# A change to a kernel

A Trainium2 kernel in raw Bass. Each change is traced through the code before it is run; then its result is given, and at the end why.

## The inputs

From the reference program:

~~~python
kernel_name = 'mk_sandwich_d1_jaxref_r8_65a3ac'
~~~

The reference program's inputs, by name, type and shape:

~~~text
L0_attn_x: float32 [8, 512, 128]
L0_attn_Wq: float32 [128, 128]
L0_attn_bq: float32 [128]
L0_attn_Wk: float32 [128, 128]
L0_attn_bk: float32 [128]
L0_attn_Wv: float32 [128, 128]
L0_attn_bv: float32 [128]
L0_attn_Wo: float32 [128, 128]
L0_attn_bo: float32 [128]
L0_attn_attn_scale: float32 [1]
L0_ffn_gate_w: float32 [16, 128]
L0_ffn_gate_b: float32 [16]
L0_ffn_We1: float32 [16, 128, 64]
L0_ffn_be1: float32 [16, 64]
L0_ffn_We2: float32 [16, 64, 128]
L0_ffn_be2: float32 [16, 128]
L0_ffn_We3: float32 [16, 128, 64]
L0_ffn_be3: float32 [16, 64]
L0_ffn_ws1: float32 [128, 128]
L0_ffn_bs1: float32 [128]
L0_ffn_ws2: float32 [128, 128]
L0_ffn_bs2: float32 [128]
L0_ffn_ws3: float32 [128, 128]
L0_ffn_bs3: float32 [128]
~~~

## The kernel

This version passes the check below. Parts that the changes do not touch are left out, as marked.

~~~python
from contextlib import ExitStack
import numpy as np
import concourse.bass as bass
from concourse import mybir
F32 = mybir.dt.float32
F32R = mybir.dt.float32r
BF16 = mybir.dt.bfloat16
ALU = mybir.AluOpType
ACT = mybir.ActivationFunctionType
AX = mybir.AxisListType
P = 128
B, T, C = 8, 512, 128
NT = T // P
# ... lines 14 to 33 left out
USES = ["xT", "otr0", "otr1", "otr2", "q", "otr3", "k", "onT", "oproj", "v", "xfT", "logits"]
TAIL = ("otr0", "otr1", "otr2", "otr3", "onT", "oproj", "xfT", "logits")
STAGE = ("xT", "q", "k", "v")
FIRST_USES = [u for u in USES if u not in TAIL]
LAST_USES = [u for u in USES if u not in STAGE]
# ... lines 39 to 41 left out
def use_number(b, name):
    if b is None:
        return STAGE.index(name)
    after_prologue = len(STAGE)
    after_first = after_prologue + len(FIRST_USES)
    if isinstance(b, int) and b == 0:
        return after_prologue + FIRST_USES.index(name)
    if isinstance(b, int) and b == B - 1:
        return after_first + len(USES) * (B - 2) + LAST_USES.index(name)
    if isinstance(b, int) and b == B:
        return after_first + len(USES) * (B - 2) + len(LAST_USES) + TAIL.index(name)
    return b * len(USES) + (after_first - len(USES) + USES.index(name))
# ... lines 54 to 65 left out
def shape_constants():
# ... lines 67 to 71 left out
    for p in range(NP - 1):
        for col in range(P):
            for half in range(2):
                c[half * E + 2 * p + col // INTER, SEL + p * P + col] = 1.0
# ... lines 76 to 80 left out
def block_kernel(nc, x, w_attn, cols, w13, w2, b13, gate_w, rows, be2, const, out):
    ctx = ExitStack()
    with ctx:
        def sb(name, shape, dt=F32):
            return ctx.enter_context(nc.sbuf_tensor(name, shape, dt))
        def sem(name):
            return ctx.enter_context(nc.semaphore(name))
# ... lines 88 to 92 left out
        wa = sb("wa", [P, 4, C])
# ... lines 94 to 98 left out
        col = sb("col", [P, 6])
        b13c = sb("b13c", [P, 2, NP])
        row = sb("row", [P, C + E])
        be = sb("be", [2 * E, C])
# ... lines 103 to 107 left out
        w2_lo = sb("w2_lo", [P, NP, C], F32R)
        halfneg = sb("halfneg", [P, NT])
        pt = sb("pt", [P, NT, HG, T])
        km = sb("km", [P, G, HG, T], F32R)
        qd = sb("qd", [P, G, T], F32R)
        vaug = sb("vaug", [P, NT, H, VW])
# ... lines 114 to 120 stand in the diff
        shift = sb("shift", [P, NT, 2 * HG])
        o_raw = sb("o_raw", [P, G, T])
        rsum = sb("rsum", [P, NT, H])
        oT_hi = sb("oT_hi", [P, T], F32R)
        oT_lo = sb("oT_lo", [P, T], F32R)
        bst = sb("bst", [P, 4, NT, 6])
# ... lines 127 to 129 left out
        xfT_hi = [sb(f"xfT_hi{i}", [P, T], F32R) for i in range(2)]
        xfT_lo = [sb(f"xfT_lo{i}", [P, T], F32R) for i in range(2)]
        xfT_kept = nc.dram_tensor("xfT_kept", [2, P, B * T], F32, kind="Internal").ap()
        xfs_hi = sb("xfs_hi", [P, T], F32R)
        xfs_lo = sb("xfs_lo", [P, T], F32R)
        lraw = sb("lraw", [P, NT, E])
        lmax = sb("lmax", [P, NT])
        after = sb("after", [P, 5, T])
        on, att, attn_n, xf = (after[:, i, :].rearrange("p (t c) -> p t c", t=NT) for i in range(4))
# ... lines 139 to 146 left out
        y_n = ptf[:, 10, :].rearrange("p (t c) -> p t c", t=NT)
        out_sb = ptf[:, 11, :].rearrange("p (t c) -> p t c", t=NT)
        kmf = km[:, :, :, :].rearrange("p g j t -> p (g j) t")
        h_hi = [kmf[:, i, :] for i in range(3)]
        h_lo = [kmf[:, 3 + i, :] for i in range(3)]
        cT = [kmf[0:2 * E, 6 + i, :] for i in range(2)]
# ... lines 153 to 159 stand in the diff
        ps_b = [ctx.enter_context(nc.psum_tensor(f"ps_b{i}", [P, 512], F32)) for i in range(2)]
        ps_o = ctx.enter_context(nc.psum_tensor("ps_o", [P, 512], F32))
        ps_m = ctx.enter_context(nc.psum_tensor("ps_m", [P, 512], F32))
        ps_h1 = [ps_a[0][:, 512 * i:512 * i + 512] for i in range(2)]
        ps_h3 = [ps_a[1][:, 512 * i:512 * i + 512] for i in range(2)]
        ps_c = ps_b
        first_banks = [ps_m[:, :], ps_a[0][:, 0:512], ps_a[1][:, 0:512], ps_o[:, :]]
        ps_y = ps_o
        x_first, x_rest = sem("x_first"), sem("x_rest")
        const_in, wattn_in, w_in = sem("const_in"), sem("wattn_in"), sem("w_in")
        attn_weights, small_hi = sem("attn_weights"), sem("small_hi")
        weights_hi, weights_lo = sem("weights_hi"), sem("weights_lo")
        operands_cleared, ones_placed, half_set = sem("operands_cleared"), sem("ones_placed"), sem("half_set")
        scores_ready, maxes_done = sem("scores_ready"), sem("maxes_done")
        shift_hi, shift_split = sem("shift_hi"), sem("shift_split")
        shift_in_psum, shift_placed = sem("shift_in_psum"), sem("shift_placed")
        st_ready, exps_done, masks_done = sem("st_ready"), sem("exps_done"), sem("masks_done")
        pv_done, o_evacuated = sem("pv_done"), sem("o_evacuated")
        misc_ready, misc_evacuated = sem("misc_ready"), sem("misc_evacuated")
        xT_hi, onT_hi, xfT_hi_done = sem("xT_hi"), sem("onT_hi"), sem("xfT_hi_done")
        stats = [sem(f"stats{i}") for i in range(4)]
        moments = [sem(f"moments{i}") for i in range(4)]
        eps_added = [sem(f"eps_added{i}") for i in range(4)]
        rstds = [sem(f"rstds{i}") for i in range(4)]
# ... lines 184 to 190 stand in the diff
        h_hi_done, h_split, down_done = sem("h_hi_done"), sem("h_split"), sem("down_done")
        y_evacuated, yT_ready, y_normed = sem("y_evacuated"), sem("yT_ready"), sem("y_normed")
        router_step, cT_in_psum, cT_ready = sem("router_step"), sem("cT_in_psum"), sem("cT_ready")
        xf_saved, combine_ready, comb_hi, km_zeroed = sem("xf_saved"), sem("combine_ready"), sem("comb_hi"), sem("km_zeroed")
# ... lines 195 to 200 stand in the diff
        def batch_of(b, width):
            return bass.ds(b * width, width) if not isinstance(b, int) else slice(b * width, (b + 1) * width)
        def third(part):
            if part == 0:
                hi, lo = (w[:, :, :].rearrange("p b c -> p (b c)") for w in (w2_hi, w2_lo))
                return hi, lo, w2_raw
            hi, lo = (w[:, part - 1, :, :].rearrange("p b c -> p (b c)") for w in (w13_hi, w13_lo))
            return hi, lo, w13_raw[:, NP * P * (part - 1):NP * P * part]
        x_dram = x.rearrange("(n p) c -> p n c", p=P)
        out_dram = out.rearrange("(n p) c -> p n c", p=P)
        @block.sync
        def _(sp):
# ... lines 213 to 221 stand in the diff
            sp.dma_start(b13c[:, :, :], b13).then_inc(const_in, 16)
            sp.dma_start(xall[:, NT:, :], x_dram[:, NT:, :]).then_inc(x_rest, 16)
            sp.dma_start(w2_raw, w2).then_inc(w_in, 16)
# ... lines 225 to 234 stand in the diff
                             qk_split[rows_of * g:rows_of * (g + 1), 0, :, :].bitcast(F32)).then_inc(kq_in[g], 16)
# ... lines 236 to 242 stand in the diff
                    sp.dma_start(km[2 * D * j:2 * D * (j + 1), g, j, :].bitcast(F32),
                                 qk_split[own, 1, 0, :].bitcast(F32).unsqueeze(1).broadcast_to([D, 2, T])
                                 ).then_inc(kq_in[g], 16)
                    sp.dma_start(km[2 * rows_of + D * j:2 * rows_of + D * (j + 1), g, j, :].bitcast(F32),
                                 qk_split[own, 1, 1, :].bitcast(F32)).then_inc(kq_in[g], 16)
            for g in range(G):
                place_group(0, g)
            def save_xf(b, number):
                sp.wait_ge(misc_evacuated, number + 1)
                sp.dma_start(xfT_kept[0, :, batch_of(b, T)], xfs_hi[:, :].bitcast(F32)).then_inc(xf_saved, 16)
                sp.dma_start(xfT_kept[1, :, batch_of(b, T)], xfs_lo[:, :].bitcast(F32)).then_inc(xf_saved, 16)
            def load_xf(b, parity):
                if not (isinstance(b, int) and b < 2):
                    sp.wait_ge(h3_ready, (b - 1) * NP)
                sp.dma_start(xfT_hi[parity][:, :].bitcast(F32), xfT_kept[0, :, batch_of(b, T)]).then_inc(xf_in[parity], 16)
                sp.dma_start(xfT_lo[parity][:, :].bitcast(F32), xfT_kept[1, :, batch_of(b, T)]).then_inc(xf_in[parity], 16)
            def store_out(b):
                sp.wait_ge(out_ready, b + 1)
                sp.dma_start(out_dram[:, batch_of(b, NT), :], out_sb).then_inc(stored, 16)
            for g in range(G):
                place_group(1, g)
            with sp.Fori(1, B - 1) as b:
                for g in range(G):
                    place_group(b + 1, g)
                save_xf(b - 1, use_number(b, "xfT"))
            sp.wait_ge(xf_saved, 32 * (B - 2) + 1)
            load_xf(0, 0)
            load_xf(1, 1)
            save_xf(B - 2, use_number(LAST, "xfT"))
            load_xf(2, 0)
            save_xf(LAST, use_number(B, "xfT"))
            sp.wait_ge(xf_saved, 32 * B + 1)
            with sp.Fori(0, B // 2 - 2) as i:
# ... lines 276 to 283 left out
            sp.wait_ge(stored, 16 * B + 1)
        @block.tensor
        def _(pe):
            ident = cst[:, IDENT:IDENT + P]
            def claim_misc(number):
                if isinstance(number, int) and number < len(STAGE):
                    return first_banks[number]
                pe.wait_ge(misc_evacuated, number)
                return ps_m[:, :]
# ... lines 293 to 296 left out
            def transpose_tiles(number, src):
                claim_misc(number)
                for t in range(NT):
                    last = nc.tensor.transpose(ps_m[:, P * t:P * t + P], src[:, t, :], ident)
                last.then_inc(misc_ready, 1)
            def project_T(number, which):
                bank = claim_misc(number)
                three_pass(bank, wa_hi[:, which, :], wa_lo[:, which, :], xnT_hi[:, :], xnT_lo[:, :]
                           ).then_inc(misc_ready, 1)
            def project_tokens(number, which, src_hi, src_lo):
                bank = claim_misc(number)
                for t in range(NT):
                    s = slice(P * t, P * t + P)
                    last = three_pass(bank[:, s], src_hi[:, s], src_lo[:, s], wa_hi[:, which, :], wa_lo[:, which, :])
                last.then_inc(misc_ready, 1)
            def scores(b, g, u):
# ... lines 313 to 318 left out
                width = T - P * t
                pitch = 512 if width > 256 else width
                a = ps_a[u % 2]
                per_bank = T // pitch
                heads_of = [heads[i:i + per_bank] for i in range(0, len(heads), per_bank)]
                banks = [a[:, T * i:T * i + len(js) * pitch].rearrange("p (j k) -> p j k", k=pitch)
                         for i, js in enumerate(heads_of)]
                for bank, js in zip(banks, heads_of):
                    nc.tensor.matmul(bank[:, :, 0:width], qd[0:ROWS, g, P * t:P * t + P],
                                     km[0:ROWS, g, js[0]:js[-1] + 1, P * t:T], start=True, stop=False)
# ... lines 329 to 357 left out
            def values(b, g, k):
                n = b * G + g
                if k == NT - 1:
                    pe.wait_ge(v_placed, n + 1)
# ... lines 362 to 365 left out
                for j in range(HG):
                    last = nc.tensor.matmul(ps_o[32 * j:32 * j + VW, 0:width], vaug[:, k, HG * g + j, :],
                                            pt[:, k, j, T - width:T], start=k == NT - 1, stop=k == 0)
                last.then_inc(pv_done, 1)
            def o_transposes(b, t, number):
                if t == 0:
                    pe.wait_ge(o_evacuated, b * G + G)
                claim_misc(number)
                for g in range(G):
                    last = nc.tensor.transpose(ps_m[:, P * g:P * g + P], o_raw[:, g, P * t:P * t + P], ident)
                last.then_inc(misc_ready, 1)
            def logits(b, number):
                claim_misc(number)
                for t in range(NT):
                    hi, lo = xfs_hi[:, P * t:P * t + P], xfs_lo[:, P * t:P * t + P]
                    nc.tensor.matmul(ps_m[:, 2 * E * t:2 * E * (t + 1)], hi,
                                     gw_split[:, :, :].rearrange("p a e -> p (a e)"), start=True, stop=False)
                    last = nc.tensor.matmul(ps_m[:, 2 * E * t:2 * E * t + E], lo, gw_hi, start=False, stop=True)
                last.then_inc(misc_ready, 1)
            def iteration(b, tail, stage):
                def use(name):
                    return use_number(b, name)
                for g in range(G):
# ... lines 389 to 398 left out
                    if g == 0 and stage:
                        pe.wait_ge(xn_ready, b + 2)
                        transpose_tiles(use("xT"), xn)
                    if g == 1 and stage:
                        project_T(use("q"), 0)
                    if g == 2 and tail:
                        project_tokens(use("oproj"), 3, oT_hi, oT_lo)
# ... lines 406 to 413 left out
                    scores_ahead(2)
                    if has_before:
                        values(*before, 0)
                    if g == 1 and tail:
                        o_transposes(b - 1, 3, use("otr3"))
# ... lines 419 to 429 stand in the diff
                        shift_rows(*follower(b, g, stage))
                    if g == 0 and tail:
                        o_transposes(b - 1, 1, use("otr1"))
                    if g == 1 and tail:
                        transpose_tiles(use("onT"), on)
                    if g == 2 and stage:
                        project_tokens(use("v"), 2, xnT_hi, xnT_lo)
                    if g == 3 and tail:
                        pe.wait_ge(xf_ready, b)
                        transpose_tiles(use("xfT"), xf)
                    scores_T(b, g, 8)
                    scores_ahead(5)
                    scores_T(b, g, 9)
                    if g == 0 and tail:
                        o_transposes(b - 1, 2, use("otr2"))
# ... lines 445 to 451 stand in the diff
            pe.wait_ge(misc_evacuated, 1)
            project_T(use_number(None, "q"), 0)
            project_T(use_number(None, "k"), 1)
            project_tokens(use_number(None, "v"), 2, xnT_hi, xnT_lo)
            pe.wait_ge(small_hi, 3)
            pe.wait_ge(misc_evacuated, len(STAGE))
# ... lines 458 to 502 left out
            def y_transposes(b):
                pe.wait_ge(y_evacuated, b + 1)
                pe.wait_ge(cT_ready, min(b + 3, B) if isinstance(b, int) else b + 3)
                for t in range(NT):
                    last = nc.tensor.transpose(ps_m[:, P * t:P * t + P], y_sb[:, P * t:P * t + P], ident)
                last.then_inc(yT_ready, 1)
            def c_transposes(b):
                pe.wait_ge(combine_ready, b + 1)
                for t in range(NT):
                    last = nc.tensor.transpose(ps_m[0:2 * E, P * t:P * t + P], comb[:, t, :], ident)
                last.then_inc(cT_in_psum, 1)
            def rest_of_last(b, p):
                if (b, p) in ((0, 0), (0, 1), (0, 3), (0, 4)):
                    t = ((0, 0), (0, 1), (0, 3), (0, 4)).index((b, p))
                    pe.wait_ge(cT_ready, 1 if t < 2 else 2)
                    o_transposes(LAST, t, use_number(B, f"otr{t}"))
                if (b, p) == (0, 6):
                    transpose_tiles(use_number(B, "onT"), on)
                if (b, p) == (0, 8):
                    project_tokens(use_number(B, "oproj"), 3, oT_hi, oT_lo)
                if (b, p) == (1, 7):
                    pe.wait_ge(y_normed, 1)
                    pe.wait_ge(xf_ready, B)
                    transpose_tiles(use_number(B, "xfT"), xf)
                if (b, p) == (1, 8):
                    logits(LAST, use_number(B, "logits"))
            def last_misc_before_c(b):
                return {0: use_number(LAST, "logits"), 1: use_number(B, "otr1"), 2: use_number(B, "oproj"),
                        3: use_number(B, "logits")}[b]
            def expert_batch(b, parity):
                for p in range(NP):
                    unit(b, p, (parity + p) % 2, not (isinstance(b, int) and b == 0) or p >= 2)
                    if isinstance(b, int) and b == 0 and p == 0:
                        for k in (3, 2, 1, 0):
                            values(LAST, G - 1, k)
                        logits(LAST - 1, use_number(LAST, "logits"))
# ... lines 539 to 559 left out
            expert_batch(LAST, 1)
            down(B - 1, NP - 2, (B - 1 + NP - 2) % 2)
            down(B - 1, NP - 1, (B - 1 + NP - 1) % 2)
            y_transposes(B - 1)
        @block.scalar
        def _(act):
# ... lines 566 to 582 stand in the diff
                act.wait_ge(misc_ready, number + 1)
                nc.scalar.activation(vraw[:, :, :].rearrange("p t c -> p (t c)"), bank_of(number), ACT.Identity
                                     ).then_inc(misc_evacuated, 1)
            def place_shift(b, g):
                act.wait_ge(shift_in_psum, b * G + (g + 1))
                nc.scalar.activation(qd[ROWS:ROWS_SHIFTED, g, :], ps_b[0][0:2 * HG, :], ACT.Identity
                                     ).then_inc(shift_placed, 1)
            def exponentials(b, g, v):
# ... lines 591 to 597 left out
                nc.scalar.activation(pt[:, k, heads[0]:heads[0] + len(heads), T - width:T], src, ACT.Exp
                                     ).then_inc(exps_done, 1)
            def evacuate_o(b, g):
                act.wait_ge(pv_done, (b * G + g) * NT + NT)
                nc.scalar.activation(o_raw[:, g, :], ps_o[:, :], ACT.Identity).then_inc(o_evacuated, 1)
# ... lines 603 to 606 left out
            def split_experts(part):
                if part == 0:
                    act.wait_ge(w_in, 32)
                    for dst, src in ((gw_hi, gw[:, :]), (be_hi[:, :], be[:, :])):
                        nc.scalar.activation(dst, src, ACT.Identity).then_inc(weights_hi, 1)
                    nc.scalar.activation(sel[:, :], cst[0:2 * E, SEL:TRI], ACT.Identity).then_inc(weights_hi, 1)
                dst, _, src = third(part)
                nc.scalar.activation(dst, src, ACT.Identity).then_inc(weights_hi, 1)
            def iteration(b, tail, stage):
                def use(name):
                    return use_number(b, name)
                for g in range(G):
                    before = (b, g - 1) if g else (b - 1, G - 1)
                    for v in range(NV):
# ... lines 621 to 625 left out
                        if v == 0 and g == 0 and stage:
                            split_hi(use("xT"), xnT_hi[:, :], 0.0, xT_hi)
                        if v == 0 and g == 1 and stage:
                            read_qk(b + 1, use("q"), 0)
                        if v == 4 and g == 1 and not tail:
                            act.wait_ge(weights_lo, 3)
                        if v == 4 and (tail or g):
                            if tail and g == 1:
                                act.wait_ge(misc_ready, use("otr3") + 1)
                            evacuate_o(*before)
                        if v == 5 and g == 1 and stage:
                            read_qk(b + 1, use("k"), 1)
                        if v == 7 and g == 1 and tail:
                            split_hi(use("onT"), oT_hi[:, :], col[:, 2:3], onT_hi)
                        if v == 7 and g == 2 and stage:
                            read_v(b + 1, use("v"))
                        if v == 7 and g == 3 and tail:
                            act.wait_ge(xf_saved, (b - 1) * 32 + 1)
# ... lines 644 to 652 stand in the diff
            split_hi(use_number(None, "xT"), xnT_hi[:, :], 0.0, xT_hi)
# ... lines 654 to 659 stand in the diff
            with act.Fori(1, B - 1) as b:
                iteration(b, tail=True, stage=True)
            iteration(B - 1, tail=True, stage=False)
            def silu_tile(b, p, par):
                q = b * NP + p
                act.wait_ge(h1_ready, q + 1)
                if not (isinstance(q, int) and q < 3):
                    act.wait_ge(h_done, q - 2)
                nc.scalar.activation(silu[p % 3], ps_h1[par], ACT.Silu, bias=b13c[:, 0, p:p + 1]).then_inc(silu_done, 1)
            def hidden_hi(b, p):
# ... lines 670 to 673 left out
                nc.scalar.activation(h_hi[p % 3], hbuf[p % 3], ACT.Identity).then_inc(h_hi_done, 1)
            def evacuate_y(b):
                act.wait_ge(down_done, b * NP + NP)
                nc.scalar.activation(y_sb, ps_y[:, :], ACT.Identity, bias=col[:, 3:4]).then_inc(y_evacuated, 1)
            def evacuate_c(b, parity):
# ... lines 679 to 681 left out
                nc.scalar.activation(cT[parity], ps_m[0:2 * E, :], ACT.Identity).then_inc(cT_ready, 1)
            def rest_of_last(b, p):
                if (b, p) == (0, 7):
                    split_hi(use_number(B, "onT"), oT_hi[:, :], col[:, 2:3], onT_hi)
                if (b, p) == (1, 8):
                    act.wait_ge(xf_saved, LAST * 32 + 1)
                    split_hi(use_number(B, "xfT"), xfs_hi[:, :], 0.0, xfT_hi_done)
# ... lines 689 to 714 left out
        def _(dve):
            def norm_stats(i, count, tiles):
                for t in range(NT):
                    nc.vector.bn_stats(bst[:, i, t, :], tiles(t)).then_inc(stats[i], 1)
                dve.wait_ge(stats[i], count * NT + NT)
                dve.sem_inc(wait_carrier[0], 1)
                for t in range(NT):
                    last = nc.vector.bn_aggr(mv[:, i, t, :], bst[:, i, t, :])
                last.then_inc(moments[i], 1)
            def normalise(i, count, tiles, dst, done):
                dve.wait_ge(rstds[i], count + 1)
                for t in range(NT):
                    last = nc.vector.tensor_scalar(dst[:, t, :], tiles(t), mv[:, i, t, 0:1], rstd[:, i, t:t + 1],
                                                   ALU.subtract, ALU.mult)
                last.then_inc(done, 1)
            def x_tile(b):
                return lambda t: xall[:, tile_of(b, t), :].rearrange("p a c -> p (a c)")
            def tile_in(buf):
                return lambda t: buf[:, t, :]
# ... lines 734 to 739 stand in the diff
                n = b * G + g
                if u == 0 and not (isinstance(n, int) and n < 2):
                    dve.wait_ge(shift_split, n - 1)
                dve.wait_ge(scores_ready, n * NU + (u + 1))
                width = T - P * t
                pitch = 512 if width > 256 else width
# ... lines 746 to 748 left out
            def normalise_o(b, t, number):
                dve.wait_ge(misc_ready, number + 1)
                heads = ps_m[:, :].rearrange("p (h w) -> p h w", w=VW)
                nc.vector.reciprocal(rsum[:, t, :], heads[:, :, D]).then_inc(sums_inverted, 1)
                dve.wait_ge(sums_inverted, b * NT + (t + 1))
                nc.vector.tensor_tensor(on[:, t, :].rearrange("p (h d) -> p h d", d=D), heads[:, :, 0:D],
                                        rsum[:, t, :].unsqueeze(2).broadcast_to([P, H, D]), ALU.mult
                                        ).then_inc(misc_evacuated, 1)
            def add_bo(number):
                dve.wait_ge(misc_ready, number + 1)
                nc.vector.tensor_tensor(att[:, :, :], ps_m[:, :].rearrange("p (t c) -> p t c", t=NT),
                                        row[:, 0:C].unsqueeze(1).broadcast_to([P, NT, C]), ALU.add
                                        ).then_inc(misc_evacuated, 1)
            def shift_logits(b, number):
                dve.wait_ge(misc_ready, number + 1)
                halves = ps_m[:, 0:NT * 2 * E].rearrange("p (t a e) -> p t a e", a=2, e=E)
                nc.vector.tensor_reduce(lraw[:, :, :], halves.rearrange("p t a e -> p t e a"), AX.X, ALU.add
                                        ).then_inc(misc_evacuated, 1)
                dve.wait_ge(misc_evacuated, number + 1)
                nc.vector.tensor_reduce(lmax[:, :], lraw[:, :, :], AX.X, ALU.max).then_inc(logit_max, 1)
                dve.wait_ge(logit_max, b + 1)
                nc.vector.tensor_tensor(gexp[:, batch_of(b, 1), :, :].rearrange("p a t e -> p (a t) e"),
                                        lraw[:, :, :], lmax[:, :].unsqueeze(2).broadcast_to([P, NT, E]),
                                        ALU.subtract).then_inc(logits_shifted, 1)
            def split_experts(part):
                dve.wait_ge(weights_hi, 4 + part)
                if part == 0:
                    for dst, src, hi in ((gw_lo, gw[:, :], gw_hi), (be_lo[:, :], be[:, :], be_hi[:, :])):
                        nc.vector.tensor_tensor(dst, src, hi.bitcast(F32), ALU.subtract
                                                ).then_inc(weights_lo, 1)
                hi, lo, src = third(part)
                nc.vector.tensor_tensor(lo, src, hi.bitcast(F32), ALU.subtract).then_inc(weights_lo, 1)
# ... lines 781 to 787 left out
            def route(part, first, after_last):
# ... lines 789 to 806 left out
                if part == "softmax":
                    dve.wait_ge(gate_exp, 1 if first == 0 else 2)
                    ge = gexp[:, first:after_last, :, :].rearrange("p b t e -> p (b t) e")
                    step(nc.vector.tensor_reduce(total, ge, AX.X, ALU.add))
                    step(nc.vector.reciprocal(inv, total))
                    tt(orig, ge, per_tile(inv), ALU.mult)
                    tt(s, orig, row[:, C:C + E].unsqueeze(1).broadcast_to([P, n, E]), ALU.add)
# ... lines 814 to 818 left out
                if part == "group sums":
# ... lines 820 to 823 left out
                    tt(gs, top, mn, ALU.add)
                if part == "ranks":
# ... lines 826 to 832 left out
                    tt(a, a, b_, ALU.add)
                    step(nc.vector.tensor_reduce(top, gt, AX.X, ALU.add))
                if part == "group mask":
                    step(nc.vector.tensor_scalar(mn, top, 2.0, None, ALU.is_lt))
                    step(nc.vector.tensor_scalar(ml, mn, BIG, BIG, ALU.mult, ALU.subtract))
                    tt(s4, s4, mn.unsqueeze(3).broadcast_to([P, n, EG, E // EG]), ALU.mult)
                    tt(s4, s4, ml.unsqueeze(3).broadcast_to([P, n, EG, E // EG]), ALU.add)
                if part == "first":
                    first_largest(a)
                if part == "second":
                    step(nc.vector.scalar_tensor_tensor(s, a, -BIG, s, ALU.mult, ALU.add))
                    first_largest(b_)
                if part == "weights":
                    tt(a, a, b_, ALU.add)
                    tt(orig, orig, a, ALU.mult)
            def combine(b):
                if not (isinstance(b, int) and b == 0):
                    dve.wait_ge(cT_in_psum, b)
                c = comb_all[:, batch_of(b, NT), :]
                nc.vector.tensor_copy(comb[:, :, 0:E].bitcast(F32R), c).then_inc(comb_hi, 1)
                dve.wait_ge(comb_hi, b + 1)
                nc.vector.tensor_tensor(comb[:, :, E:2 * E].bitcast(F32R), c, comb[:, :, 0:E], ALU.subtract
                                        ).then_inc(combine_ready, 1)
# ... lines 856 to 862 stand in the diff
                for place, part in (((1, 3), "pairs"), ((2, 2), "group sums"), ((2, 4), "ranks"),
                                    ((2, 5), "group mask"), ((3, 1), "first"), ((3, 3), "second"), ((3, 4), "weights")):
                    if (g, m) == place:
                        route(part, 0, ROUTED_EARLY)
                if (g, m) == (3, 4):
                    combine(0)
            def iteration(b, tail, stage, stage_norm):
                def use(name):
                    return use_number(b, name)
                for g in range(G):
                    for m in range(NU):
                        if units_ahead(b, g, stage, m):
                            maxima(*units_ahead(b, g, stage, m))
# ... lines 876 to 889 stand in the diff
                        if m == 2:
                            if g == 1 and tail:
                                normalise_o(b - 1, 3, use("otr3"))
                            if g == 2 and stage_norm:
                                dve.wait_ge(misc_ready, use("xT") + 1)
                                normalise(0, b + 2, x_tile(b + 2), xn, xn_ready)
# ... lines 896 to 901 stand in the diff
                                normalise(1, b - 1, tile_in(att), attn_n, attn_normed)
                        if m == 4 and g == 0 and tail:
                            normalise_o(b - 1, 1, use("otr1"))
                        if m == 4 and g == 1 and tail:
                            split_lo(oT_lo[:, :], oT_hi[:, :], onT_hi, b - 1, col[:, 2:3])
                        if m == 4 and g == 3 and tail:
                            split_lo(xfs_lo[:, :], xfs_hi[:, :], xfT_hi_done, b - 1)
                        if m == 5:
                            if g == 0 and tail:
                                normalise_o(b - 1, 2, use("otr2"))
                            if g == 3 and tail:
                                shift_logits(b - 1, use("logits"))
# ... lines 914 to 918 left out
            dve.wait_ge(x_first, 16)
            norm_stats(0, 0, x_tile(0))
            dve.wait_ge(attn_weights, 1)
            nc.vector.tensor_tensor(wa_lo[:, :, :], wa[:, :, :], wa_hi[:, :, :].bitcast(F32), ALU.subtract
                                    ).then_inc(attn_weights, 1)
# ... lines 924 to 932 stand in the diff
            for u in range(NU):
                maxima(0, 0, u)
            for u in range(NU // 2):
                maxima(0, 1, u)
            iteration(0, tail=False, stage=True, stage_norm=True)
            with dve.Fori(1, B - 2) as b:
                iteration(b, tail=True, stage=True, stage_norm=True)
            iteration(B - 2, tail=True, stage=True, stage_norm=False)
            iteration(B - 1, tail=True, stage=False, stage_norm=False)
            def hidden(b, p, par):
# ... lines 943 to 947 left out
                if p == 0:
                    nc.vector.scalar_tensor_tensor(hbuf[0], ps_h3[par], b13c[:, 1, 0:1], silu[0], ALU.add, ALU.mult
                                                   ).then_inc(h_done, 1)
                    return
                nc.vector.scalar_tensor_tensor(gated[p % 3], ps_h3[par], b13c[:, 1, p:p + 1], silu[p % 3],
                                               ALU.add, ALU.mult).then_inc(gated_done, 1)
                dve.wait_ge(gated_done, b * (NP - 1) + p)
                nc.vector.tensor_tensor(hbuf[p % 3], ps_c[par][:, :], gated[p % 3], ALU.mult).then_inc(h_done, 1)
            def y_tiles(t):
                return ps_m[:, P * t:P * t + P]
            def rest_of_last(b, p):
                if (b, p) in ((0, 0), (0, 1), (0, 3), (0, 4)):
                    t = ((0, 0), (0, 1), (0, 3), (0, 4)).index((b, p))
                    normalise_o(LAST, t, use_number(B, f"otr{t}"))
                if (b, p) == (0, 6):
                    split_lo(oT_lo[:, :], oT_hi[:, :], onT_hi, LAST, col[:, 2:3])
                if (b, p) == (0, 8):
                    add_bo(use_number(B, "oproj"))
                if (b, p) == (1, 0):
                    dve.wait_ge(misc_evacuated, use_number(B, "oproj") + 1)
                    norm_stats(1, LAST, tile_in(att))
                if (b, p) == (1, 1):
                    normalise(1, LAST, tile_in(att), attn_n, attn_normed)
                if (b, p) == (1, 3):
                    dve.wait_ge(x2_ready, B)
                    norm_stats(2, LAST, x_tile(LAST))
                if (b, p) == (1, 5):
                    normalise(2, LAST, x_tile(LAST), xf, xf_ready)
                if (b, p) == (1, 7):
                    split_lo(xfs_lo[:, :], xfs_hi[:, :], xfT_hi_done, LAST)
                if (b, p) == (1, 8):
                    shift_logits(LAST, use_number(B, "logits"))
# ... lines 980 to 983 left out
            def finish(b):
                dve.wait_ge(y_normed, b + 1)
                dve.wait_ge(stored, b * 16 + 1)
                nc.vector.tensor_tensor(out_sb, y_n, xall[:, batch_of(b, NT), :], ALU.add).then_inc(out_ready, 1)
            def expert_batch(b, parity):
                for p in range(NP):
# ... lines 990 to 994 left out
                    if p == 4 and not (isinstance(b, int) and b == 0):
                        dve.wait_ge(yT_ready, b)
                        norm_stats(3, b - 1, y_tiles)
# ... lines 998 to 1008 left out
            norm_stats(3, B - 1, y_tiles)
# ... lines 1010 to 1012 left out
        def _(pool):
            def carry_wait():
                pool.sem_inc(wait_carrier[1], 1)
            def inverse_deviation(i, count):
                pool.wait_ge(moments[i], count + 1)
                carry_wait()
                nc.gpsimd.tensor_scalar(ve[:, i, :], mv[:, i, :, 1], EPS, 1.0, ALU.add, ALU.mult
                                        ).then_inc(eps_added[i], 1)
# ... lines 1021 to 1031 stand in the diff
                    pool.wait_ge(pv_done, (s * G + g - G) * NT + NT)
                carry_wait()
                nc.gpsimd.tensor_scalar(vaug[:, :, HG * g:HG * (g + 1), 0:D],
                                        vraw[:, :, D * HG * g:D * HG * (g + 1)].rearrange("p t (h d) -> p t h d", d=D),
                                        1.0, 1.0, ALU.mult, ALU.mult).then_inc(v_placed, 1)
                pool.wait_ge(v_placed, s * G + (g + 1))
            def mask_exponentials(b, g, upper):
# ... lines 1039 to 1042 left out
                d = T - P
# ... lines 1044 to 1050 left out
                nc.gpsimd.memset(pt[0:CHUNK, k, :, d + CHUNK:T], 0.0).then_inc(masks_done, 1)
                pool.wait_ge(masks_done, n * 6 + (3 if upper else 6))
            def split_shift(b, g):
# ... lines 1054 to 1062 left out
                nc.gpsimd.tensor_tensor(shift[:, :, HG:2 * HG].bitcast(F32R), src, shift[:, :, 0:HG], ALU.subtract
                                        ).then_inc(shift_split, 1)
                pool.wait_ge(shift_split, n + 1)
            def add_x(b):
                pool.wait_ge(attn_normed, b + 1)
                v = xall[:, batch_of(b, NT), :]
                nc.gpsimd.tensor_tensor(v, v, attn_n[:, :, :], ALU.add).then_inc(x2_ready, 1)
                pool.wait_ge(x2_ready, b + 1)
            def iteration(b, tail, stage, v_number, stage_norm):
                def use(name):
                    return use_number(b, name)
# ... lines 1074 to 1090 stand in the diff
                    if g == 1 and stage_norm:
                        inverse_deviation(0, b + 2)
                    if g == 2 and tail:
                        add_x(b - 1)
                    if g == 3 and stage:
                        for gg in range(G - 1):
# ... lines 1097 to 1103 stand in the diff
                nc.gpsimd.tensor_scalar(km[ROWS:ROWS_SHIFTED, g, :, :],
                                        cst[ROWS:ROWS_SHIFTED, ONES:ONES + HG].unsqueeze(2).broadcast_to(
                                            [ROWS_SHIFTED - ROWS, HG, T]), 1.0, 1.0, ALU.mult, ALU.mult
                                        ).then_inc(operands_cleared, 1)
                pool.wait_ge(operands_cleared, g + 1)
            clear_operand(0)
# ... lines 1110 to 1116 left out
            for g in range(G - 1):
                place_v(0, g, use_number(None, "v"))
            split_shift(0, 0)
            iteration(0, False, True, use_number(None, "v"), True)
            iteration(1, True, True, use_number(0, "v"), True)
            with pool.Fori(2, B - 2) as b:
                iteration(b, True, True, use_number(b, "v") - len(USES), True)
            iteration(B - 2, True, True, use_number(B - 3, "v"), False)
            iteration(B - 1, True, False, use_number(B - 2, "v"), False)
            mask_exponentials(B - 1, G - 1, False)
            def hidden_lower(b, p):
                q = b * NP + p
                pool.wait_ge(h_hi_done, q + 1)
                nc.gpsimd.tensor_tensor(h_lo[p % 3], hbuf[p % 3], h_hi[p % 3].bitcast(F32), ALU.subtract
# ... lines 1131 to 1147 left out
_OUT = ((B, T, C), "float32")
def kernel(**inputs):
# ... lines 1150 to 1157 left out
    w_attn = np.stack([at("Wq").T, at("Wk").T, at("Wv").T, at("Wo").T], axis=1)
    cols = np.stack([at("bq"), at("bk"), at("bv"), ff("bs2"),
# ... lines 1160 to 1162 left out
    b13 = np.stack([np.concatenate([ff("bs1")[None], ff("be1").reshape(E // 2, P)], axis=0).T,
                    np.concatenate([ff("bs3")[None], ff("be3").reshape(E // 2, P)], axis=0).T], axis=1)
    rows = np.broadcast_to(np.concatenate([at("bo"), ff("gate_b")])[None, :], (P, C + E))
    arrays = {
        "x": a["L0_attn_x"].reshape(B * T, C), "w_attn": w_attn, "cols": cols, "w13": w13, "w2": w2, "b13": b13,
        "gate_w": ff("gate_w").T, "rows": rows, "be2": np.concatenate([ff("be2"), ff("be2")], axis=0),
# ... lines 1169 to 1174 left out
    args.append(nc.dram_tensor("out_0", (B * T, C), F32, kind="ExternalOutput").ap())
# ... lines 1176 to 1178 left out
~~~

## The check

Each version is built for the chip and then run in the instruction-level simulator with its race detector on. The run must end, and the outputs must be finite and agree with the reference within bounds. A version can fail by a data race, a semaphore race, a deadlock, NaN or inf, wrong values, a read of memory that it has not written, or a refusal by the build. The simulator fills memory that was never written with NaN and refuses most reads of bytes that still belong to an earlier tile. The race detector takes semaphore waits and drains, with what follows from them, as order. Queue order serves between TensorE's matmuls and transposes, except in the row-tile case below; on another engine it does not order a compute instruction's write after an earlier compute instruction's read, whatever the distance. It also counts as data races, when nothing orders them, two engines on one PSUM bank and 32-partition quadrant, reads included; two matmuls from different row tiles of one tiling mode into one bank and quadrant; and two Pool instructions in which different Q7 cores both read or both write the same 16 partitions, the cores being counted from each operand's start partition. A wait on an engine's compute instruction covers its earlier compute instructions. Most reads of SBUF or PSUM bytes last written under another tensor's name are refused, padding included.

## Change 1, to the kernel above

~~~diff
--- before.py
+++ after.py
@@ -114,7 +114,7 @@
         xn = sb("xn", [P, NT, C])
         xnT_hi = sb("xnT_hi", [P, T], F32R)
         xnT_lo = sb("xnT_lo", [P, T], F32R)
-        qk_f = sb("qk_f", [P, 2, T])
+        spare = sb("spare", [P, 2, T])
         qk_split = sb("qk_split", [P, 2, 2, T], F32R)
         vraw = sb("vraw", [P, NT, C])
         negmax = sb("negmax", [P, 2, NT, HG])
@@ -153,7 +153,7 @@
         comb = sb("comb", [P, NT, 2 * E])
         comb_all = sb("comb_all", [P, B * NT, E])
         router_tiles = [xn[:, :, :].rearrange("p t c -> p (t c)"), vraw[:, :, :].rearrange("p t c -> p (t c)"),
-                        qk_f[:, 0, :], qk_f[:, 1, :]]
+                        spare[:, 0, :], spare[:, 1, :]]
         router_groups = [wa[:, i, :] for i in range(4)]
         rm = [sb(f"rm{i}", [P, B * NT]) for i in range(4)]
         ps_a = [ctx.enter_context(nc.psum_tensor(f"ps_a{i}", [P, 1024], F32)) for i in range(2)]
@@ -184,7 +184,7 @@
         xn_ready, attn_normed, x2_ready, xf_ready = sem("xn_ready"), sem("attn_normed"), sem("x2_ready"), sem("xf_ready")
         sums_inverted, logit_max, gate_exp = sem("sums_inverted"), sem("logit_max"), sem("gate_exp")
         logits_shifted = sem("logits_shifted")
-        qk_lower_done, v_placed = sem("qk_lower_done"), sem("v_placed")
+        qk_hi_done, v_placed, q_scaled = sem("qk_hi_done"), sem("v_placed"), sem("q_scaled")
         kq_in = [sem(f"kq_in{g}") for g in range(G)]
         h1_ready, h3_ready, silu_done, gated_done, h_done = (
             sem("h1_ready"), sem("h3_ready"), sem("silu_done"), sem("gated_done"), sem("h_done"))
@@ -195,6 +195,8 @@
         xf_in = [sem("xf_in0"), sem("xf_in1")]
         wait_carrier = [sem("wait_carrier_dve"), sem("wait_carrier_pool")]
         out_ready, stored = sem("out_ready"), sem("stored")
+        def bank_of(number):
+            return first_banks[number] if isinstance(number, int) and number < len(STAGE) else ps_m[:, :]
         block = ctx.enter_context(nc.Block())
         def tile_of(b, t):
             return bass.ds(b * NT + t, 1) if not isinstance(b, int) else slice(b * NT + t, b * NT + t + 1)
@@ -213,9 +215,9 @@
             sp.sem_inc(xf_saved, 1)
             sp.sem_inc(stored, 1)
             sp.dma_start(xall[:, 0:NT, :], x_dram[:, 0:NT, :]).then_inc(x_first, 16)
+            sp.dma_start(col[:, 0:5], cols).then_inc(wattn_in, 16)
             sp.dma_start(wa[:, :, :], w_attn).then_inc(wattn_in, 16)
             sp.dma_start(cst[:, :], const).then_inc(const_in, 16)
-            sp.dma_start(col[:, 0:5], cols).then_inc(const_in, 16)
             sp.dma_start(row[:, :], rows).then_inc(const_in, 16)
             sp.dma_start(gw[:, :], gate_w).then_inc(const_in, 16)
             sp.dma_start(be[:, :], be2).then_inc(const_in, 16)
@@ -225,10 +227,10 @@
             sp.dma_start(w13_raw, w13).then_inc(w_in, 16)
             def place_group(s, g):
                 if isinstance(s, int) and s == 0:
-                    sp.wait_ge(qk_lower_done, 1)
+                    sp.wait_ge(misc_evacuated, use_number(None, "q") + 1)
                 else:
                     if g == 0:
-                        sp.wait_ge(qk_lower_done, s * 2 + 2)
+                        sp.wait_ge(misc_evacuated, use_number(0 if isinstance(s, int) else s - 1, "k") + 1)
                     sp.wait_ge(st_ready, s * (G * NV) + (NV * (g + 1) - G * NV))
                 rows_of = HG * D
                 sp.dma_start(qd[0:2 * rows_of, g, :].bitcast(F32),
@@ -236,7 +238,7 @@
                 sp.dma_start(qd[2 * rows_of:ROWS, g, :].bitcast(F32),
                              qk_split[rows_of * g:rows_of * (g + 1), 0, 0, :].bitcast(F32)).then_inc(kq_in[g], 16)
                 if isinstance(s, int) and s == 0:
-                    sp.wait_ge(qk_lower_done, 2)
+                    sp.wait_ge(misc_evacuated, use_number(None, "k") + 1)
                     sp.wait_ge(operands_cleared, g + 1)
                 for j in range(HG):
                     own = slice(rows_of * g + D * j, rows_of * g + D * (j + 1))
@@ -419,11 +421,11 @@
                     scores_T(b, g, 4)
                     scores_ahead(3)
                     scores_T(b, g, 5)
-                    if g == 0 and tail:
-                        o_transposes(b - 1, 0, use("otr0"))
                     if g == 1 and stage:
                         project_T(use("k"), 1)
                     scores_T(b, g, 6)
+                    if g == 0 and tail:
+                        o_transposes(b - 1, 0, use("otr0"))
                     scores_ahead(4)
                     scores_T(b, g, 7)
                     if follower(b, g, stage):
@@ -445,7 +447,7 @@
                     scores_T(b, g, 10)
                     if g == 3 and tail and stage:
                         logits(b - 1, use("logits"))
-            pe.wait_ge(const_in, 96)
+            pe.wait_ge(const_in, 80)
             pe.wait_ge(xn_ready, 1)
             transpose_tiles(use_number(None, "xT"), xn)
             pe.wait_ge(attn_weights, 2)
@@ -566,17 +568,14 @@
             def split_hi(number, dst, bias, done):
                 act.wait_ge(misc_ready, number + 1)
                 nc.scalar.activation(dst, ps_m[:, :], ACT.Identity, bias=bias).then_inc(done, 1)
-            def bank_of(number):
-                return first_banks[number] if isinstance(number, int) and number < len(STAGE) else ps_m[:, :]
             def read_qk(s, number, which):
                 if which == 0 and not (isinstance(s, int) and s == 0):
                     for g in range(G):
                         act.wait_ge(kq_in[g], s * (16 * GROUP_DMAS))
                 act.wait_ge(misc_ready, number + 1)
-                scale, bias = (col[:, 4:5], col[:, 5:6]) if which == 0 else (1.0, col[:, 1:2])
-                nc.scalar.activation(qk_split[:, which, 0, :], bank_of(number), ACT.Identity, bias=bias, scale=scale)
-                nc.scalar.activation(qk_f[:, which, :], bank_of(number), ACT.Identity, bias=bias, scale=scale
-                                     ).then_inc(misc_evacuated, 1)
+                bias = col[:, 5:6] if which == 0 else col[:, 1:2]
+                nc.scalar.activation(qk_split[:, which, 0, :], bank_of(number), ACT.Identity, bias=bias
+                                     ).then_inc(qk_hi_done, 1)
             def read_v(s, number):
                 if not (isinstance(s, int) and s == 0):
                     act.wait_ge(v_placed, s * G)
@@ -644,9 +643,11 @@
                             split_hi(use("xfT"), xfs_hi[:, :], 0.0, xfT_hi_done)
                         if v == 5 and g < 3 and not tail:
                             split_experts(g)
-            act.wait_ge(wattn_in, 16)
+            act.wait_ge(wattn_in, 32)
+            nc.scalar.activation(wa[:, 0, :], wa[:, 0, :], ACT.Identity, scale=col[:, 4:5]).then_inc(q_scaled, 1)
+            act.wait_ge(q_scaled, 1)
             nc.scalar.activation(wa_hi[:, :, :], wa[:, :, :], ACT.Identity).then_inc(attn_weights, 1)
-            act.wait_ge(const_in, 96)
+            act.wait_ge(const_in, 80)
             nc.scalar.activation(ident_bf[:, :], cst[:, IDENT:IDENT + P], ACT.Identity).then_inc(small_hi, 1)
             nc.scalar.activation(mask_bf[:, :], cst[:, MASK:MASK + P], ACT.Identity).then_inc(small_hi, 1)
             nc.scalar.activation(col[:, 5:6], col[:, 0:1], ACT.Identity, scale=col[:, 4:5]).then_inc(small_hi, 1)
@@ -654,6 +655,7 @@
             act.wait_ge(small_hi, 3)
             read_qk(0, use_number(None, "q"), 0)
             read_qk(0, use_number(None, "k"), 1)
+            act.wait_ge(misc_evacuated, use_number(None, "k") + 1)
             read_v(0, use_number(None, "v"))
             place_shift(0, 0)
             iteration(0, tail=False, stage=True)
@@ -734,6 +736,12 @@
             def split_lo(dst, hi, hi_done, count, bias=0.0):
                 dve.wait_ge(hi_done, count + 1)
                 nc.vector.scalar_tensor_tensor(dst, ps_m[:, :], bias, hi.bitcast(F32), ALU.add, ALU.subtract
+                                               ).then_inc(misc_evacuated, 1)
+            def split_qk_lo(s, number, which):
+                dve.wait_ge(qk_hi_done, s * 2 + (which + 1))
+                bias = col[:, 5:6] if which == 0 else col[:, 1:2]
+                nc.vector.scalar_tensor_tensor(qk_split[:, which, 1, :], bank_of(number), bias,
+                                               qk_split[:, which, 0, :].bitcast(F32), ALU.add, ALU.subtract
                                                ).then_inc(misc_evacuated, 1)
             def maxima(b, g, u):
                 t, heads = MAX_UNITS[u]
@@ -856,7 +864,6 @@
             def early_route(g, m):
                 if (g, m) == (1, 0):
                     dve.wait_ge(v_placed, B * G)
-                    dve.wait_ge(qk_lower_done, 2 * B)
                     dve.wait_ge(xn_ready, B)
                     dve.wait_ge(attn_weights, 2)
                     route("softmax", 0, ROUTED_EARLY)
@@ -876,14 +883,16 @@
                         if m == 0:
                             if g == 0 and stage:
                                 split_lo(xnT_lo[:, :], xnT_hi[:, :], xT_hi, b + 1)
-                            if g == 1 and stage_norm:
-                                norm_stats(0, b + 2, x_tile(b + 2))
+                            if g == 1 and stage:
+                                split_qk_lo(b + 1, use("q"), 0)
                             if g == 2 and tail:
                                 add_bo(use("oproj"))
                             if g == 3 and tail:
                                 dve.wait_ge(x2_ready, b)
                                 norm_stats(2, b - 1, x_tile(b - 1))
                         if m == 1:
+                            if g == 0 and stage_norm:
+                                norm_stats(0, b + 2, x_tile(b + 2))
                             if g == 2 and tail:
                                 dve.wait_ge(misc_evacuated, use("oproj") + 1)
                                 norm_stats(1, b - 1, tile_in(att))
@@ -896,6 +905,8 @@
                             if g == 3 and tail:
                                 normalise(2, b - 1, x_tile(b - 1), xf, xf_ready)
                         if m == 3:
+                            if g == 1 and stage:
+                                split_qk_lo(b + 1, use("k"), 1)
                             if g == 0 and tail:
                                 normalise_o(b - 1, 0, use("otr0"))
                             if g == 2 and tail:
@@ -924,9 +935,7 @@
             normalise(0, 0, x_tile(0), xn, xn_ready)
             split_lo(xnT_lo[:, :], xnT_hi[:, :], xT_hi, 0)
             for which, name in enumerate(("q", "k")):
-                dve.wait_ge(misc_evacuated, use_number(None, name) + 1)
-                nc.vector.tensor_tensor(qk_split[:, which, 1, :], qk_f[:, which, :],
-                                        qk_split[:, which, 0, :].bitcast(F32), ALU.subtract).then_inc(qk_lower_done, 1)
+                split_qk_lo(0, use_number(None, name), which)
             dve.wait_ge(x_rest, 16)
             norm_stats(0, 1, x_tile(1))
             normalise(0, 1, x_tile(1), xn, xn_ready)
@@ -1021,11 +1030,6 @@
                 pool.wait_ge(eps_added[i], count + 1)
                 nc.gpsimd.tensor_tensor(rstd[:, i, :], ve[:, i, :], halfneg[:, :], ALU.pow).then_inc(rstds[i], 1)
                 pool.wait_ge(rstds[i], count + 1)
-            def qk_lower(s, number, which):
-                pool.wait_ge(misc_evacuated, number + 1)
-                nc.gpsimd.tensor_tensor(qk_split[:, which, 1, :], qk_f[:, which, :],
-                                        qk_split[:, which, 0, :].bitcast(F32), ALU.subtract).then_inc(qk_lower_done, 1)
-                pool.wait_ge(qk_lower_done, s * 2 + (which + 1))
             def place_v(s, g, number):
                 pool.wait_ge(misc_evacuated, number + 1)
                 if not (isinstance(s, int) and s == 0):
@@ -1074,17 +1078,12 @@
                 for g in range(G):
                     if tail or g:
                         mask_exponentials(*((b, g - 1) if g else (b - 1, G - 1)), False)
-                    if g == 1 and stage:
-                        qk_lower(b + 1, use("q"), 0)
                     if g == 3 and tail:
                         inverse_deviation(2, b - 1)
                     if follower(b, g, stage):
                         split_shift(*follower(b, g, stage))
                     if g == 0:
                         place_v(b, G - 1, v_number)
-                    if g == 1:
-                        if stage:
-                            qk_lower(b + 1, use("k"), 1)
                     if g == 2 and tail:
                         inverse_deviation(1, b - 1)
                     mask_exponentials(b, g, True)
@@ -1097,7 +1096,7 @@
                             place_v(b + 1, gg, use("v"))
             pool.wait_ge(half_set, 1)
             inverse_deviation(0, 0)
-            pool.wait_ge(const_in, 96)
+            pool.wait_ge(const_in, 80)
             def clear_operand(g):
                 nc.gpsimd.memset(km[:, g, :, :].rearrange("p j t -> p (j t)").bitcast(F32), 0.0).then_inc(km_zeroed, 1)
                 pool.wait_ge(km_zeroed, g + 1)
~~~

### Trace

1. Hunks in order.
- `qk_f` becomes `spare`, same shape. `router_tiles` follows it.
- Semaphore `qk_lower_done` goes; `qk_hi_done` and `q_scaled` come.
- `bank_of` moves to kernel scope.
- The DMA into `col` moves from `const_in` to `wattn_in`.
- `place_group` waits on `misc_evacuated` instead of `qk_lower_done`.
- PE: `otr0` moves behind `scores_T(b, g, 6)`. Waits of 96 become 80 on PE, ACT and Pool.
- ACT: `read_qk` writes only the high half and increments `qk_hi_done`. `wa[:, 0, :]` is scaled in place. A wait stands before `read_v`.
- DVE: new `split_qk_lo`, called in the prologue and at (g, m) = (1, 0) and (1, 3). `norm_stats(0, b + 2, ...)` moves from (1, 0) to (0, 1). One wait leaves `early_route`.
- Pool: `qk_lower` and its two calls go.

2. DMA counts. `const_in` now gets cst, row, gw, be and b13c: 5 × 16 = 80. `wattn_in` gets col and wa: 32, and ACT waits 32. Both are full totals, so no partial sum of two DMAs can pass. Is `col` ordered for other readers? DVE reads `col[:, 1:2]` and `col[:, 5:6]` only after `qk_hi_done`, which ACT raises after its wait of 32 and after `act.wait_ge(small_hi, 3)`. That order holds.

3. Scaling of `wa`. ACT writes `wa[:, 0, :]` in place, raises `q_scaled`, waits for it, then makes `wa_hi` and raises `attn_weights`. DVE forms `wa_lo` after `attn_weights` ≥ 1, so it reads the scaled weights. Is the value the same? Earlier the scale acted on the output partition; now it acts on the input channel, since `w_attn` stacks `at("Wq").T`. The two agree only if column 4 is uniform. The line that fills column 4 is left out. A softmax scale common to all heads would be uniform, and nothing printed says otherwise. The bias `col[:, 5:6]` is still column 0 times column 4, so q = scale·xW + scale·bq.

4. `split_qk_lo` operands: PSUM tensor, pointer scalar in SBUF, SBUF tensor, F32R output. Only one tensor input comes from PSUM, as the Trainium skill's PSUM page demands. All start at partition 0, so no quadrant mismatch arises. The bytes of `qk_split[:, which, 0, :]` are written by ACT, and the wait is `s * 2 + (which + 1)`: 1 and 2 for s=0, 3 and 4 for s=1, 15 and 16 for s=7. ACT raises it twice per batch, q then k. The counts agree.

5. Bank conflicts. ACT reads the bank, completes, raises `qk_hi_done`; then DVE reads; then `misc_evacuated` frees it. In the prologue q sits in `ps_a[0]`, k in `ps_a[1]`, v in `ps_o`, xT in `ps_m`. ACT reading k while DVE reads q touches separate banks. PE waits `misc_evacuated` 4 before scores reuse `ps_a`. No pair meets.

6. Could `misc_evacuated` be met by the wrong increment? Prologue increments: xT by DVE (1), q by DVE (2), k by DVE (3), v by ACT. Without order, v could arrive before k; `act.wait_ge(misc_evacuated, use_number(None, "k") + 1)` waits for 3 before `read_v`. In steady state PE's `claim_misc` waits for each earlier use of the single bank, so increments are serial whatever engine makes them.

7. SP waits. `FIRST_USES` has 4 entries, `after_first` = 8. s=0 waits 2 for q, 3 for k. s=1 waits `use_number(0, "k")` + 1 = 6 + 1 = 7. In the loop s = b + 1: b=1 gives 12 + 2 + 1 = 15; b=6 gives 75. Batch 1 starts at 8 and k has index 6, so number 14 matches. The k increment follows the q increment on DVE, and each followed ACT's high half, so all four blocks of `qk_split` have landed before the DMA.

8. Overwriting `qk_split`. ACT's `read_qk(s, ..., 0)` waits for every `kq_in[g]` at s·16·GROUP_DMAS, so older DMA reads are done. DVE's low write follows ACT's increment and inherits that. DVE's earlier read of the high half preceded the SP wait and hence those DMAs. This is closed by the same `kq_in` waits.

9. Deadlock. Use order is xT, otr0, otr1, otr2, q, otr3, k, onT. DVE's order: xT at (0,0), otr0 (0,3), otr1 (0,4), otr2 (0,5), q (1,0), otr3 (1,2), k (1,3), onT (1,4). It matches. For k, PE issues `project_T` behind `scores_T(b, g, 5)`, ACT reads at v=5, and DVE waits at m=3. PE's `scores_ahead(3)` precedes k, so the maxima at m=3 can run first. For the q part some PE lines are left out, but q's `claim_misc` needs only otr2's evacuation, already issued by DVE at (0,5). `otr0` moved later remains before `otr1` and before `scores_ahead(4)`; DVE at m=3 needs `scores_ahead(3)`, issued before it. No cycle appears.

10. Moved `norm_stats(0, b + 2)`. Does `bn_aggr` overwrite `mv[:, 0]` before `normalise(0, b + 1)` has read it? Queue order on DVE would not serve. At (0,0) `split_lo` waits `xT_hi` ≥ b + 2; ACT raises that after `misc_ready`, and PE transposed after `pe.wait_ge(xn_ready, b + 2)`, which the last normalise instruction raises. So the reads are complete. `bst` was read by the older `bn_aggr`, ordered through `moments`, Pool and `rstds`. Pool's new write of `rstd[:, 0]` waits on `moments`, raised after the same chain. For b=0 the prologue normalise of tile 1 stands in that place with `xn_ready` 2.

11. Removed waits. `early_route` dropped the wait for `qk_lower_done`; that guarded `qk_f`, and `spare` has no other printed user. Did it also order `xn`? PE's last read of `xn` precedes `xT_hi` = 8, which DVE waited on. `vraw` keeps `v_placed`, `wa` keeps `attn_weights`; ACT's in-place write and read of `wa` precede its first increment. On Pool, the dropped waits on `misc_evacuated` were for its own `qk_split` and `qk_f` reads; `place_v`, `inverse_deviation` and `add_x` carry their own waits. The bodies of `mask_exponentials` and `split_shift` are partly left out, and the printed lines show no dependence on q or k.

12. Build. SBUF total is unchanged, one semaphore is added net, and `bank_of` is defined after `first_banks`. For iteration 0, number 5 for q is not below 4, so it gives `ps_m`, agreeing with PE.

13. Weighing. No fault was found. The riskiest new access is DVE's read of the projection bank beside ACT's, closed by `dve.wait_ge(qk_hi_done, s * 2 + (which + 1))`. The remaining doubt is a non-uniform column 4 or an unseen wait in left-out lines. The forecast is a pass.

Verdict before the run: it passes the check (chance of passing: 85 in 100).

### Result

The version passed the check.

## Why change 1 passed

A near version failed with a semaphore race:

~~~text
SemaphoreRace: Activation (I-2713) increments semaphore 124:misc_evacuated from 3 to 4 and is not ordered after SP (I-66)'s wait for it >= 2, which can be met by DVE (I-3759) (incremented it to 2) and also by this update: on hardware the wait may pass after either.
~~~

From that version to this one:

~~~diff
--- before.py
+++ after.py
@@ -656,4 +656,5 @@
             read_qk(0, use_number(None, "q"), 0)
             read_qk(0, use_number(None, "k"), 1)
+            act.wait_ge(misc_evacuated, use_number(None, "k") + 1)
             read_v(0, use_number(None, "v"))
             place_shift(0, 0)
~~~

The place that could most easily have broken is the shared count `misc_evacuated` in the prologue. The change moves q's and k's increments from ACT's `read_qk` to DVE's `split_qk_lo`, while v's increment stays on ACT. SP now waits on that count: `use_number(None, "q") + 1` is 2 and `use_number(None, "k") + 1` is 3.

The intended order is xT (1), q (2) and k (3) by DVE, then v (4) by ACT. The xT transposes and the three projections use four different banks, so `claim_misc` imposes no wait between them. The line `act.wait_ge(misc_evacuated, use_number(None, "k") + 1)` before `read_v` makes ACT wait for 3. Its increment can then only be the fourth.

The near version lacks just that line. Its message names ACT's increment "from 3 to 4" as not ordered after SP's wait for 2, which DVE met. After xT alone, v could supply the second count, and SP could copy q from `qk_split` before its low half was written. That early copy was not run; the message says that on hardware the wait may pass after either. The rule behind the message: an increment that a wait did not count must be ordered after that wait or after the increments that it counted.

The trace in hindsight. Step 6 decided it: it recounts the increments 1 to 4 and quotes the wait for 3 before `read_v`, the one line the near version lacks. It speaks of v arriving before k; the message's pair is v against SP's wait for 2, which the same line covers. Step 13 ranked the bank read behind `qk_hi_done` as riskiest, while the near run shows the count. Steps 3 (the contents of column 4), 9 (`scores_ahead` and `units_ahead`) and 11 (the bodies of `mask_exponentials` and `split_shift`) rested partly on left-out lines. The pass settles column 4 for the test's inputs, and the deadlock doubt in the simulator.

To carry over. When increments of one counting semaphore move to another engine, list every increment with its engine and check that each one that a wait does not count is ordered after that wait or after the increments that it counted, above all in a prologue where separate banks remove the wait between uses.
